# A change to a kernel

A Trainium2 kernel in raw Bass. Each change is traced through the code before it is run; then its result is given, and at the end why.

## The inputs

From the reference program:

~~~python
kernel_name = 'mk_conv_attn_hybrid_d2_conv_nhwc384_r4_b7fde9'
~~~

The reference program's inputs, by name, type and shape:

~~~text
x: float32 [16, 16, 16, 96]
L0_conv_qkv_w: float32 [288, 96]
L0_conv_qkv_b: float32 [288]
L0_conv_proj_w: float32 [96, 96]
L0_conv_proj_b: float32 [96]
L0_conv_logit_scale: float32 [12, 1, 1]
L0_conv_cpb_w1: float32 [128, 2]
L0_conv_cpb_b1: float32 [128]
L0_conv_cpb_w2: float32 [12, 128]
L1_attn_qkv_w: float32 [96, 288]
L1_attn_qkv_b: float32 [288]
L1_attn_proj_w: float32 [96, 96]
L1_attn_proj_b: float32 [96]
L1_attn_gate: float32 [96]
L1_ffn_gate_w: float32 [96, 4]
L1_ffn_gate_b: float32 [4]
L1_ffn_w1: float32 [4, 96, 384]
L1_ffn_b1: float32 [4, 384]
L1_ffn_w2: float32 [4, 384, 96]
L1_ffn_b2: float32 [4, 96]
~~~

## The kernel

This version passes the check below. Parts that the changes do not touch are left out, as marked.

~~~python
from contextlib import ExitStack
import numpy as np
import concourse.bass as bass
from concourse import mybir
F32 = mybir.dt.float32
F16 = mybir.dt.float16
BF16 = mybir.dt.bfloat16
F32R = mybir.dt.float32r
ALU = mybir.AluOpType
ACT = mybir.ActivationFunctionType
AX = mybir.AxisListType
B, HW, C = 16, 16, 96
T = HW * HW
# ... lines 14 to 17 left out
WIN, SHIFT = 8, 4
KEYS = 64
# ... lines 20 to 22 left out
NEAR = QBLOCK + BAND
# ... lines 24 to 34 left out
EXPERTS, TOP, HID = 4, 2, 384
# ... lines 36 to 40 left out
def build(nc, a, out):
    ctx = ExitStack()
    with ctx:
        def sb(name, shape, dt=F32):
            return ctx.enter_context(nc.sbuf_tensor(name, shape, dt))
        def sem(name):
            return ctx.enter_context(nc.semaphore(name))
# ... lines 48 to 69 left out
        band_f = sb("band_f", [P, 2, NEAR])
# ... lines 71 to 90 left out
        score_banks = [ctx.enter_context(nc.psum_tensor(f"score_banks{i}", [P, 2, 512], F32)) for i in range(2)]
        w1_loaded, w2_loaded, experts_loaded = sem("w1_loaded"), sem("w2_loaded"), sem("experts_loaded")
        tables_set, bias_split = sem("tables_set"), sem("bias_split")
        buffers = [attention_buffers(sb, layer) for layer in range(2)]
        s = locals()
        setup = loads_and_tables(nc, sb, sem, a, s)
        layers = [attention(nc, sb, sem, s, layer) for layer in range(2)]
        whole_program(nc, s, setup, layers, experts(nc, sb, sem, s, out))
# ... lines 99 to 120 left out
def set_once_pool(pool, nc, bufs, layer, done):
# ... lines 122 to 131 left out
    for v in vals:
        for g in range(2):
            rows = slice(g * KEYS, (g + 1) * KEYS)
            nc.gpsimd.memset(v[rows, :, :, g * vd + d:g * vd + d + 1], 1.0).then_inc(done, 1)
# ... lines 136 to 145 left out
def first_guess(act, nc, value, log, guess, ready, logged, guessed, part=0):
    act.wait_ge(*ready)
    nc.scalar.activation(log, value, ACT.Ln).then_inc(logged, 1)
    act.wait_ge(logged, part + 1)
    nc.scalar.activation(guess, log, ACT.Exp, scale=-0.5).then_inc(guessed, 1)
# ... lines 151 to 158 left out
def loads_and_tables(nc, sb, sem, a, s):
# ... lines 160 to 164 left out
    NREL = (2 * WIN - 1) ** 2
# ... lines 166 to 176 left out
    cpb_t = sb("cpb_t", [KEYS, NREL])
    cpb_x = sb("cpb_x", [KEYS, WIN, 2 * WIN - 1, WIN])
    bias_f = sb("bias_f", [KEYS, PAIRS0, KEYS])
    bias_k = sb("bias_k", [KEYS, PAIRS0, KEYS])
    slot_tail = sb("slot_tail", [P, 2, 2, SLOT0 - 3 * D0])
    logit = sb("logit", [P, HEADS0])
    col_dram = nc.dram_tensor("col_scratch", (HEADS0, WIN, (2 * WIN - 1) * WIN), F32)
# ... lines 184 to 189 stand in the diff
    cpb_mm, cpb_relu, cpb_exp, cpb_table, table_step = (sem("cpb_mm"), sem("cpb_relu"), sem("cpb_exp"),
                                                        sem("cpb_table"), sem("table_step"))
    col_stored, bias_loaded = sem("col_stored"), sem("bias_loaded")
    key_loaded, factor_set = sem("key_loaded"), sem("factor_set")
    half_set = sem("half_set")
    set_once, group_loaded, w_qkv1_loaded, w_proj1_loaded = (sem("set_once"), sem("group_loaded"),
                                                             sem("w_qkv1_loaded"), sem("w_proj1_loaded"))
    bias_rounded, tails_set = sem("bias_rounded"), sem("tails_set")
    gn_logged, gn_guessed, gn_newton_step = sem("gn_logged"), sem("gn_guessed"), sem("gn_newton_step")
# ... lines 199 to 206 left out
    wsq_ready, wsums_ready, wscale_step, wscale_pow = (sem("wsq_ready"), sem("wsums_ready"), sem("wscale_step"),
                                                       sem("wscale_pow"))
    scale_step, inv_step = sem("scale_step"), sem("inv_step")
    side = 2 * WIN - 1
    def group_sums(part):
        first, end = GROUP_PARTS[part]
        return bank[2 + part][0:C, 0:2 * (end - first)].rearrange("c (a b) -> c a b", a=2)
    def store_columns(eng):
        eng.wait_ge(cpb_table, 1)
        for half in range(2):
# ... lines 217 to 226 stand in the diff
        sp.dma_start(perm[:], a["permutations"]).then_inc(perm_loaded, 16)
        xv = token_pairs(a["x"])
        for i in range(4):
            part = slice(i * B // 4, (i + 1) * B // 4)
            sp.dma_start(x_pairs[:, part, :], xv[:, part, :]).then_inc(x_loaded[i], 16)
        sp.dma_start(s["w_qkv"][0][:], a["w_qkv0"]).then_inc(weights_loaded, 16)
        sp.dma_start(s["w_proj"][0][:], a["w_proj0"]).then_inc(weights_loaded, 16)
# ... lines 234 to 240 stand in the diff
        sp.dma_start(s["w2"][:], a["w2"]).then_inc(s["w2_loaded"], 16)
        sp.dma_start(s["earlier"][:], a["earlier"].partition_broadcast(P)).then_inc(s["experts_loaded"], 16)
    def gpsimd_program(pool):
# ... lines 244 to 250 stand in the diff
        pool.wait_ge(set_once, SET_ONCE)
# ... lines 252 to 257 stand in the diff
    def scalar_program(act):
        act.dma_start(cpb_w1[:], a["cpb_w1"]).then_inc(table_loaded, 16)
        act.dma_start(rel_table[:], a["rel_table"]).then_inc(table_loaded, 16)
        act.dma_start(cpb_w2[:], a["cpb_w2"]).then_inc(table_loaded, 16)
        act.dma_start(group_avg[:], a["group_avg"]).then_inc(group_loaded, 16)
        act.preload_act_table_set("natural_log_exp_and_others")
        act.wait_ge(cpb_mm, 1)
        nc.scalar.activation(cpb_h[:], bank[3][:, 0:2 * NREL], ACT.Relu).then_inc(cpb_relu, 1)
        act.wait_ge(cpb_mm, 2)
        nc.scalar.activation(cpb_e[:], bank[2][0:KEYS, 0:NREL], ACT.Exp, scale=-1.0).then_inc(cpb_exp, 1)
    def scalar_logit(act):
        act.wait_ge(scale_step, 1)
        nc.scalar.activation(logit[:], logit[:], ACT.Exp).then_inc(scale_step, 1)
    def scalar_images(act, images):
        for b in images:
            act.wait_ge(xT_ready, b + 1)
            nc.scalar.activation(xT_all[:, b, :], score_banks[1][0:C, b % 2, 0:T], ACT.Copy).then_inc(xT_copied, 1)
    def scalar_group(act, part):
        u = slice(*GROUP_PARTS[part])
# ... lines 277 to 283 stand in the diff
        act.wait_ge(key_loaded, 16 * WIN)
        keys = bias_k[:].rearrange("k (t r) q -> k r t q", r=2)
        for r in range(2):
            nc.scalar.activation(s["key_factor"][r * KEYS:(r + 1) * KEYS, :, :], keys[:, r], ACT.Exp).then_inc(
                factor_set, 1)
    def tensor_program(pe):
        pe.wait_ge(table_loaded, 16 * 3)
        nc.tensor.matmul(bank[3][:, 0:2 * NREL], cpb_w1[:], rel_table[:], start=True, stop=True).then_inc(cpb_mm, 1)
        pe.wait_ge(perm_loaded, 16)
    def tensor_table(pe):
        pe.wait_ge(cpb_relu, 1)
        for half in range(2):
            rows = slice(half * KEYS // 2, (half + 1) * KEYS // 2)
            last = nc.tensor.matmul(bank[2][rows, 0:NREL], cpb_w2[:, rows], cpb_h[:, half * NREL:(half + 1) * NREL],
# ... lines 298 to 313 left out
        nc.tensor.matmul(group_sums(part), group_avg[:], gn_sum[:, :, slice(*GROUP_PARTS[part])], start=True,
                         stop=True).then_inc(gn_group, 1)
    def tensor_weight_sums(pe):
        pe.wait_ge(wsq_ready, 1)
        nc.tensor.matmul(score_banks[0][:, 0, 0:2 * C], ones97[:], wsq[:], start=True,
                         stop=True).then_inc(wsums_ready, 1)
    def vector_program(v):
# ... lines 321 to 337 stand in the diff
            nc.vector.bn_stats(stats[:, b, :], xT_all[:, b, :]).then_inc(stats_ready, 1)
    def vector_identities(v):
        v.wait_ge(perm_loaded, 16)
        v.tensor_copy(s["ident_bf"][:], ident)
        v.tensor_copy(s["ident_h"][:], ident)
        for part in range(2):
            rows = slice(part * KEYS, (part + 1) * KEYS)
            v.tensor_scalar(s["twice_ident"][rows, :].rearrange("p (w q) -> p w q", w=2),
# ... lines 346 to 351 stand in the diff
                tails_set, 1)
    def vector_weight_squares(v):
        v.wait_ge(w_qkv1_loaded, 16)
        v.tensor_tensor(wsq[:], w_qkv1[0:K1, 0:2 * C], w_qkv1[0:K1, 0:2 * C], ALU.mult).then_inc(wsq_ready, 1)
    def vector_head_scale(v):
        v.wait_ge(scale_step, 2)
        v.memset(head_scale[:, HEADS0:], QK_SCALE0)
        v.tensor_scalar(head_scale[:, 0:HEADS0], logit[:], QK_SCALE0, None, ALU.mult).then_inc(inv_step, 1)
# ... lines 360 to 386 left out
        u = slice(*GROUP_PARTS[part])
        newton_root(v, gn_scale[:, u], gn_var[:, u], gn_guess[:, u], gn_tmp[:, u], gn_guessed, gn_newton_step, part)
        v.scalar_tensor_tensor(gn_shift[:, u], gn_mean[:, u], -1.0, gn_scale[:, u], ALU.mult,
                               ALU.mult).then_inc(s["tables_set"], 1)
        v.wait_ge(s["tables_set"], part + 1)
    def vector_weight_max(v):
        v.wait_ge(wsums_ready, 1)
# ... lines 394 to 399 stand in the diff
        v.wait_ge(wscale_step, 1)
        v.tensor_scalar(wmax[:], wmax[:], float(K1), 1e-30, ALU.mult, ALU.max).then_inc(wscale_step, 1)
    def vector_bias_split(v):
        v.wait_ge(bias_rounded, 1)
        v.tensor_tensor(s["bias_h"][KEYS:P, :], bias_f[:].rearrange("p h j -> p (h j)"), s["bias_h"][0:KEYS, :],
                        ALU.subtract).then_inc(s["bias_split"], 1)
    def key_factor_ready(v):
        v.wait_ge(factor_set, 2)
    def vector_scales(v):
# ... lines 409 to 415 left out
        v.tensor_scalar(exp_scale1[:], exp_scale1[:], float(D1) ** -0.5, None, ALU.mult)
    def tables_ready(eng):
        eng.wait_ge(s["tables_set"], 1)
        eng.wait_ge(set_once, SET_ONCE + 2)
        eng.wait_ge(tails_set, 2)
    def weights_ready(pe):
        pe.wait_ge(weights_loaded, 16 * 2)
    return {"weight_scale": gpsimd_weight_scale, "act_key_factor": scalar_key_factor, "weight_max": vector_weight_max,
            "images_copied": tensor_images_copied, "act_images": scalar_images, "act_group": scalar_group, "act_logit": scalar_logit,
            "pe_images": tensor_images, "pe_table": tensor_table, "pe_group": tensor_group, "pe_weight_sums": tensor_weight_sums,
            "dve_images": vector_images, "dve_group_sums": vector_group_sums, "identities": vector_identities,
# ... lines 427 to 433 stand in the diff
def norm_statistics(v, s, q, part, image_done):
    u, step, P3 = slice(*NORM_PARTS[part]), q["ln_step"], 3 * part
    half, total, dif, var = s["ln_half"][:, u, :], s["ln_sum"][:, u], s["ln_dif"][:, u], s["ln_var"][:, u]
    v.wait_ge(image_done, NORM_PARTS[part][1] // PER_IMAGE)
    v.tensor_tensor(total, half[:, :, 1], half[:, :, 4], ALU.add)
    v.tensor_tensor(dif, half[:, :, 1], half[:, :, 4], ALU.subtract)
    v.tensor_tensor(var, half[:, :, 2], half[:, :, 5], ALU.add).then_inc(step, 1)
# ... lines 441 to 459 left out
def at_least(eng, semaphore, count):
    if not (isinstance(count, int) and count <= 0):
        eng.wait_ge(semaphore, count)
def attention(nc, sb, sem, s, layer):
# ... lines 464 to 471 left out
    half = heads // 2 * keys
# ... lines 473 to 488 left out
    probs = bufs["probs"]
    probsT = sb("probsT" + L, [P, pairs, P])
    rsum = sb("rsum" + L, [P, heads])
    o_tm = sb("o_tm" + L, [P, PER_IMAGE, C])
    xn_tm = sb("xn_tm" + L, [P, PER_IMAGE, C])
    qk_bank, v_bank, t_bank, o_bank = bank
    stackT_ps = t_bank[:].bitcast(F16)
# ... lines 496 to 509 stand in the diff
    def pe_stacks(pe, n, k):
        if on(n + 1):
            at_least(pe, q["stack_ready"], n + 2)
            st = stacks[(k + 1) % len(stacks)][:].rearrange("p h e -> p (h e)")
            for t in range(2 * TILES3):
                last = pe.transpose(stackT_ps[:, t * P:(t + 1) * P], st[:, t * P:(t + 1) * P], ident_h[:])
            last.then_inc(q["stackT_ready"], 1)
    def pe_bias(pe, n, k):
        if on(n):
            at_least(pe, q["probsT_copied_a"], n - 1)
            at_least(pe, q["probsT_copied_b"], n - 1)
            pe.matmul(score_banks[k][:, 0, 0:half], s["twice_ident"][:], s["bias_h"][:], start=True, stop=False,
                      skip_group_check=True)
    def pe_mask(pe, k):
        for g2 in range(2):
            Sg = score_banks[k][:, g2, 0:half]
# ... lines 526 to 528 left out
    def pe_products(pe, k, together):
        S = score_banks[k]
        for t in range(TILES3):
            for g in together:
                g2 = g // 2 if first else g
                rows = slice(slot * g, slot * (g + 1))
                at = (t * 2 + g % 2) * KEYS if first else t * keys
                for w in range(P // qrows):
                    k0 = w * KEYS if first else k * P + w * QBLOCK + FAR
                    last = pe.matmul(S[w * qrows:(w + 1) * qrows, g2, at:at + keys],
                                     qT[rows, t, w * qrows:(w + 1) * qrows], kT[rows, t, k0:k0 + keys],
                                     start=first and g == 2 and t == 0, stop=True, skip_group_check=True)
        return last
    def pe_first_row_groups(pe, n, k):
        if on(n):
            at_least(pe, q["qkT_ready"], n + 1)
            pe_products(pe, k, (0, 2)).then_inc(q["row_group_done"], 1)
    def pe_second_row_groups(pe, n, k):
        if on(n):
            at_least(pe, q["row_group_done"], n + 1)
            pe_products(pe, k, (1, 3)).then_inc(q["scores_ready"], 1)
    def pe_scores(pe, n, b, k):
        if on(n):
            if k == 0 and on(n + 2):
                at_least(pe, q["xnT_ready"], b + 2)
            at_least(pe, q["qkT_ready"], n + 1)
            pe_mask(pe, k)
            pe_products(pe, k, (0, 1)).then_inc(q["scores_ready"], 1)
    def buffer_of(k, odd, ahead):
        return vals[(2 * odd + k + ahead) % len(vals)]
    def pe_values(pe, n, b, k, odd):
        if on(n - 1):
            at_least(pe, q["probsT_copied_a"], n)
            if first:
                at_least(pe, q["probsT_copied_b"], n)
            at_least(pe, q["v_ready"], n)
# ... lines 565 to 569 left out
            for h2 in range(pairs):
                for w in range(P // qrows):
                    rows = slice(w * qrows, (w + 1) * qrows)
                    last = pe.matmul(o_bank[rows, pair_of[h2] * 2 * vd:(pair_of[h2] + 1) * 2 * vd],
                                     probsT[:, h2, rows], buffer_of(k, odd, -1)[:, w, pair_of[h2], :],
                                     start=True, stop=True)
            last.then_inc(q["pv_ready"], 1)
    def pe_project_qk(pe, n, b, k, x):
        if on(n + 2):
            at = halo + k * P
            if k == 0 and (first or not on(n)):
                at_least(pe, q["xnT_ready"], b + 2)
            at_least(pe, q["qk_ready"], n + 2)
            pe.matmul(qk_bank[:, 0:2 * C], x[:, at:at + P], w_qkv[:, 0:2 * C], start=True,
                      stop=True).then_inc(q["qk_proj_ready"], 1)
    def pe_shift(pe, n, k):
        if on(n):
            at_least(pe, q["negmax_ready"], n + 1)
            for g2 in range(2):
                Sg = score_banks[k][:, g2, 0:half].rearrange("p (h j) -> p h j", j=keys)
# ... lines 590 to 592 left out
            last.then_inc(q["shifted_ready"], 1)
    def pe_project_v(pe, u, k, x):
        if on(u):
            at_least(pe, q["v_ready"], u)
# ... lines 597 to 601 left out
            last.then_inc(q["v_proj_ready"], 1)
    def pe_output_transpose(pe, u, b):
        if on(u - 1):
            at_least(pe, q["o_ready"], u)
            to = o_bank[0:C, OT_AT:OT_AT + T]
            if first:
                quarters = to.rearrange("c (i a t) -> c i a t", i=PER_IMAGE, a=4)
                pe.transpose(quarters[:, :, 1:3, :], o_tm[:, 0, :], perm[:, 2, :])
                last = pe.transpose(quarters[:, :, 0:4:3, :], o_tm[:, 1, :], perm[:, 3, :])
            else:
                pairs_of = to.rearrange("c (i k j) -> c k j i", i=PER_IMAGE, k=PER_IMAGE)
# ... lines 613 to 623 left out
    def pe_probs_transpose(pe, u, k):
        if on(u):
            at_least(pe, q["probs_ready"], u + 1)
            for i in range(pairs):
                to = score_banks[k][:, i // TILES3, (i % TILES3) * P:(i % TILES3 + 1) * P]
                last = pe.transpose(to, probs[:, i * P:(i + 1) * P], ident)
            last.then_inc(q["probsT_ready"], 1)
    def pe_step(pe, b, k, odd, between=None):
# ... lines 632 to 655 left out
        if k == 1 and on(n + 3):
            at_least(pe, q["xn_ready"], b + 3)
            for i in range(PER_IMAGE):
                last = pe.transpose(score_banks[0][0:C, i, INPUT_AT:INPUT_AT + P], xn_tm[:, i, :], ident)
            last.then_inc(q["xnT_ps"], 1)
# ... lines 661 to 668 left out
    def act_values(act, n, k, odd):
        if on(n + 1):
            at_least(act, q["v_proj_ready"], n + 2)
            at_least(act, q["pv_ready"], n + 2 - len(vals))
            to = buffer_of(k, odd, 1)
# ... lines 674 to 676 left out
            for rows, windows in ((low, near), (high, far)):
                nc.scalar.activation(to[low, windows, :, 0:d], src[rows, :, :, 0:d], ACT.Copy)
                last = nc.scalar.activation(to[high, windows, :, vd:vd + d], src[rows, :, :, d:2 * d], ACT.Copy)
            last.then_inc(q["v_ready"], 1)
    def act_squares(act, n):
        if on(n + 2):
            at_least(act, q["qk_proj_ready"], n + 3)
            at_least(act, q["sumsq_ready"], n + 2)
            nc.scalar.activation(sq[:], qk_bank[:, 0:2 * C], ACT.Square).then_inc(q["squares_ready"], 1)
    def act_exp(act, n, k):
        if on(n):
            at_least(act, q["shifted_ready"], n + 1)
            if first:
                nc.scalar.activation(probs[:].rearrange("p (g c) -> p g c", g=2), score_banks[k][:, :, 0:half],
                                     ACT.Exp, scale=1.0 / (QK_SCALE0 * QK_SCALE0)).then_inc(q["probs_ready"], 1)
            else:
                nc.scalar.activation(probs[:].rearrange("p (t g j) -> p g t j", g=2, j=KEYS)[:, :, :, FAR:],
                                     score_banks[k][:, :, 0:half].rearrange("p g (t j) -> p g t j", j=keys),
                                     ACT.Exp, scale=s["exp_scale1"][:, 0:1]).then_inc(q["probs_ready"], 1)
    def act_transposed_stacks(act, n, k):
        if on(n + 1):
            at_least(act, q["stackT_ready"], n + 2)
# ... lines 699 to 701 left out
            nc.scalar.activation(kT[:, :, kcol:kcol + P], st[:, TILES3:2 * TILES3, :],
                                 ACT.Copy).then_inc(q["qkT_ready"], 1)
    def act_norm_guess(act, n):
        if on(n + 2):
            at_least(act, q["sumsq_ready"], n + 3)
            at_least(act, q["rnorm_ready"], n + 2)
            nc.scalar.activation(log_sum[:], sumsq[:], ACT.Ln).then_inc(q["log_ready"], 1)
            at_least(act, q["log_ready"], n + 3)
            nc.scalar.activation(guess[:], log_sum[:], ACT.Exp, scale=-0.5).then_inc(q["guess_ready"], 1)
    def act_copy_probs(act, u, k):
        if on(u):
            at_least(act, q["probsT_ready"], u + 1)
            if first:
                nc.scalar.activation(probsT[:, 0:TILES3, :].rearrange("p t e -> p (t e)"),
                                     score_banks[k][:, 0, 0:TILES3 * P], ACT.Copy).then_inc(q["probsT_copied_a"], 1)
            else:
                nc.scalar.activation(probsT[:].rearrange("p t e -> p (t e)"),
                                     score_banks[k][:, 0, 0:TILES3 * P], ACT.Copy).then_inc(q["probsT_copied_a"], 1)
# ... lines 720 to 735 left out
    def dve_max(v, n, k):
        if on(n):
            at_least(v, q["scores_ready"], n + 1)
            v.tensor_reduce(negmax[:].rearrange("p (g h) -> p g h", g=2),
                            score_banks[k][:, :, 0:half].rearrange("p g (h j) -> p g h j", j=keys), AX.X, ALU.max,
                            negate=True).then_inc(q["negmax_ready"], 1)
# ... lines 742 to 769 left out
    def dve_sum_squares(v, n):
        if on(n + 2):
            at_least(v, q["squares_ready"], n + 3)
            v.tensor_reduce(sumsq[:], sq[:].rearrange("p (h e) -> p h e", e=d), AX.X,
                            ALU.add).then_inc(q["squares_summed"], 1)
    def dve_bound_squares(v, n):
        if on(n + 2):
            at_least(v, q["squares_summed"], n + 3)
            v.scalar_tensor_tensor(sumsq[:], sumsq[:], 1e-24, s["inv_scale2"][:], ALU.max,
                                   ALU.mult).then_inc(q["sumsq_ready"], 1)
    def dve_scale(v, n):
        if on(n + 2):
            at_least(v, q["guess_ready"], n + 3)
            v.scalar_tensor_tensor(newton[:], guess[:], -0.5, guess[:], ALU.mult,
                                   ALU.mult).then_inc(q["newton_step"], 1)
            at_least(v, q["newton_step"], 2 * n + 5)
            v.tensor_tensor(newton[:], newton[:], sumsq[:], ALU.mult).then_inc(q["newton_step"], 1)
            at_least(v, q["newton_step"], 2 * n + 6)
            v.scalar_tensor_tensor(rnorm[:], newton[:], 1.5, guess[:], ALU.add,
                                   ALU.mult).then_inc(q["rnorm_ready"], 1)
            at_least(v, q["stack_ready"], n + 2)
            at_least(v, q["rnorm_ready"], n + 3)
            v.tensor_tensor(qk[:], qk_bank[:, 0:2 * C].rearrange("p (h e) -> p h e", e=d),
                            rnorm[:, :, None].to_broadcast([P, 2 * heads, d]), ALU.mult).then_inc(q["qk_ready"], 1)
    def dve_image(v, n, b, odd):
        if on(n + 3):
            at_least(v, q["v_proj_ready"], n + 1)
            v.tensor_scalar(xnT[0:C, odd * T:(odd + 1) * T], s["xT_all"][:, b + 2, :],
                            s["gn_scale"][:, bass.ds(b + 2, 1)], s["gn_shift"][:, bass.ds(b + 2, 1)],
                            ALU.mult, ALU.add).then_inc(q["xnT_ready"], 1)
    def dve_step(v, b, k, odd, between=None):
        n = 2 * b + k
        dve_max(v, n, k)
        if first:
# ... lines 804 to 807 left out
            if on(n - 1):
                at_least(v, q["probsT_ready"], n)
                v.tensor_tensor(probsT[:, TILES3:, :].rearrange("p t (w e) -> p t w e", w=2),
                                score_banks[1 - k][:, 1, 0:TILES3 * P].rearrange("p (t w e) -> p t w e", t=TILES3, w=2),
                                s["key_factor"][:, :, None, :].to_broadcast([P, TILES3, 2, KEYS]),
                                ALU.mult).then_inc(q["probsT_copied_b"], 1)
# ... lines 814 to 822 left out
        if on(n + 2):
            at_least(v, q["stack_ready"], n + 2)
            at_least(v, q["qk_proj_ready"], n + 3)
            v.tensor_tensor(qk[:].rearrange("p (a h) e -> p a (h e)", a=2),
                            qk_bank[:, 0:2 * C].rearrange("p (a e) -> p a e", a=2),
                            s["fac1"][:, :, None].to_broadcast([P, 2, C]), ALU.mult).then_inc(q["qk_ready"], 1)
# ... lines 829 to 831 left out
        if k == 1 and on(n + 3):
            at_least(v, q["v_proj_ready"], n + 3)
            at_least(v, q["xnT_ps"], b + 3)
            v.tensor_copy(xnT[0:C, halo:].rearrange("c (t i) -> c i t", i=PER_IMAGE),
                          score_banks[0][0:C, :, INPUT_AT:INPUT_AT + P]).then_inc(q["xnT_ready"], 1)
# ... lines 837 to 842 left out
    def normalise(v, img):
        at_least(v, q["xnT_ps"], img)
# ... lines 845 to 849 left out
        last.then_inc(q["xn_ready"], 1)
    ahead = 2
    def act_stacks(act, n, k):
        if on(n + ahead):
            stack = stacks[(k + ahead) % len(stacks)]
            at_least(act, q["qk_ready"], n + ahead + 1)
            at_least(act, q["stackT_ready"], n + ahead + 1 - len(stacks))
            nc.scalar.activation(stack[:, heads:, 0:2 * d].rearrange("p h (e d) -> p h e d", d=d),
                                 qk[:, heads:, None, :].to_broadcast([P, heads, 2, d]), ACT.Copy).then_inc(q["k_hi"], 1)
    def pool_step(pool, b, k, odd):
        n = 2 * b + k
        if on(n + ahead):
            stack = stacks[(k + ahead) % len(stacks)]
            at_least(pool, q["qk_ready"], n + ahead + 1)
            at_least(pool, q["stackT_ready"], n + ahead + 1 - len(stacks))
            nc.gpsimd.tensor_tensor(stack[:, 0:heads, 0:3 * d].rearrange("p h (e d) -> p h e d", d=d)[:, :, 0:3:2, :],
                                    qk[:, 0:heads, None, :].to_broadcast([P, heads, 2, d]),
                                    ones[:, 0:1, None, None].to_broadcast([P, heads, 2, d]),
                                    ALU.mult).then_inc(q["q_hi"], 1)
            at_least(pool, q["q_hi"], n + ahead + 1)
            nc.gpsimd.tensor_tensor(stack[:, 0:heads, d:2 * d], qk[:, 0:heads, :], stack[:, 0:heads, 0:d], ALU.subtract)
            at_least(pool, q["k_hi"], n + ahead + 1)
            nc.gpsimd.tensor_tensor(stack[:, heads:, 2 * d:3 * d], qk[:, heads:, :], stack[:, heads:, 0:d],
                                    ALU.subtract).then_inc(q["stack_ready"], 1)
# ... lines 874 to 881 left out
def steps(eng, step, first, end):
    for n in range(first, end):
        step(eng, n // 2, n % 2, n // 2 % 2)
def middle_steps(eng, step):
    with eng.Fori(1, (B - 2) // 2) as i:
        for odd in range(2):
            step(eng, 2 * i + odd, 0, odd)
            step(eng, 2 * i + odd, 1, odd)
def whole_program(nc, s, setup, layers, moe):
# ... lines 891 to 893 left out
    w1_split, w2_split = q0["w1_split"], q0["w2_split"]
    def pe_last_units(pe):
# ... lines 896 to 898 left out
        pe.wait_ge(q1["qk_ready"], N)
# ... lines 900 to 910 left out
        pe.wait_ge(q1["v_ready"], N)
        pe.wait_ge(s["experts_loaded"], 16)
        pe.wait_ge(s["w1_loaded"], 16 * 2)
        moe["pe_gates"](pe, 0)
        a1["pe_probs_transpose"](pe, N - 1, 1)
        moe["pe_gates"](pe, 1)
    with nc.Block() as block:
# ... lines 918 to 923 stand in the diff
            pool.wait_ge(s["w1_loaded"], 16 * 2)
            pool.wait_ge(s["w2_loaded"], 16)
            def pool_middle(pool, b, k, odd):
                a0["pool"](pool, b, k, odd)
                split_weights(nc, s, q0, 2 * b + k)
            middle_steps(pool, pool_middle)
            steps(pool, a0["pool"], N - 4, N - 2)
            pool.wait_ge(w1_split, MIDDLE)
            pool.wait_ge(w2_split, MIDDLE)
            steps(pool, a1["pool"], -3, 4)
            middle_steps(pool, a1["pool"])
            steps(pool, a1["pool"], N - 4, N)
            moe["pool"](pool)
        @block.sync
        def _(sp):
            setup["sync"](sp)
            moe["sync"](sp)
# ... lines 941 to 956 stand in the diff
            a0["dve_bound_squares"](v, -2)
            setup["weight_max"](v)
            a0["dve_scale"](v, -2)
            setup["dve_images"](v, range(7, 10))
            a0["dve_sum_squares"](v, -1)
            a0["dve_bound_squares"](v, -1)
            setup["bias_split"](v)
            a0["dve_image"](v, -1, -1, 1)
            a0["dve_scale"](v, -1)
            setup["dve_images"](v, range(10, 12))
            def last_images():
                setup["dve_images"](v, range(12, B))
# ... lines 969 to 979 left out
            setup["scales"](v)
# ... lines 981 to 1012 left out
            a1["dve_output"](v, N, B)
            moe["dve_count"](v)
            a1["dve_statistics"](v, N, B)
            a1["dve_residual"](v, N + 1, B)
            a1["dve_statistics"](v, N + 2, B + 1)
            moe["dve"](v, lambda: norm_statistics(v, s, qm, 1, q1["stat_ready"]))
        @block.scalar
        def _(act):
# ... lines 1021 to 1029 stand in the diff
            setup["act_images"](act, range(12, 14))
            a0["act_stacks"](act, -2, 0)
            setup["act_bias"](act)
            a0["act_squares"](act, -1)
            setup["act_images"](act, range(14, 15))
            a0["act_norm_guess"](act, -1)
            setup["act_images"](act, range(15, B))
            a0["act_transposed_stacks"](act, -1, 1)
# ... lines 1038 to 1053 left out
            moe["act_inputs"](act, 0)
            a1["act_exp"](act, N - 1, 1)
            moe["act_inputs"](act, 1)
            a1["act_copy_probs"](act, N - 1, 1)
            moe["act"](act)
        @block.tensor
        def _(pe):
# ... lines 1061 to 1069 stand in the diff
            setup["pe_weight_sums"](pe)
            setup["pe_images"](pe, range(12, 14))
            a0["pe"](pe, -1, 1, 1, lambda: setup["pe_images"](pe, range(14, B)))
            setup["images_copied"](pe)
            pe.wait_ge(s["bias_split"], 1)
            a0["pe_bias"](pe, 0, 0)
            steps(pe, a0["pe"], 0, 1)
# ... lines 1077 to 1082 left out
            pe.wait_ge(q0["qk_ready"], N)
            pe.wait_ge(q0["v_ready"], N)
# ... lines 1085 to 1104 left out
def split_weights(nc, s, q, n):
# ... lines 1106 to 1108 left out
    nc.gpsimd.tensor_tensor(s["w1_hi"][:, one], s["w1"][:, one], unit[0:K1, 0:1].to_broadcast([K1, SLICE1]),
                            ALU.mult).then_inc(q["w1_rounded"], 1)
    nc.gpsimd.tensor_tensor(hi[:, two], flat[:, two], unit[:, 0:1].to_broadcast([P, SLICE2]),
                            ALU.mult).then_inc(q["w2_rounded"], 1)
    at_least(nc.gpsimd, q["w1_rounded"], n - 3)
    nc.gpsimd.tensor_tensor(s["w1_lo"][:, one], s["w1"][:, one], s["w1_hi"][:, one],
                            ALU.subtract).then_inc(q["w1_split"], 1)
    at_least(nc.gpsimd, q["w2_rounded"], n - 3)
    nc.gpsimd.tensor_tensor(lo[:, two], flat[:, two], hi[:, two], ALU.subtract).then_inc(q["w2_split"], 1)
def is_chunk(c, number):
    return isinstance(c, int) and c == number
def experts(nc, sb, sem, s, out):
# ... lines 1121 to 1137 left out
    half = B // 2
    spread = [s["xT_all"][:, k * half:(k + 1) * half, :].rearrange("c (u a) (b p) -> c u (a b) p", u=CT, p=P)
# ... lines 1140 to 1154 left out
    names = ("ln_step", "ln_logged", "ln_guessed", "ln_newton_step", "xn_ready", "xn_pool_ready", "xT_ps",
# ... lines 1156 to 1159 left out
    q = {n: sem("moe_" + n) for n in names}
    spread_loaded = [sem(f"moe_spread_loaded{k}") for k in range(2)]
    stored = [sem(f"moe_stored{k}") for k in range(2)]
# ... lines 1163 to 1171 left out
    def pe_inputs(pe, c):
        if c < 2:
            pe.wait_ge(q["xn_ready"], c + 1)
# ... lines 1175 to 1180 left out
    def pe_gates(pe, c):
# ... lines 1182 to 1184 left out
        for j in range(CT):
            u = CT * c + j
            to = g_bank[:, u * EXPERTS:(u + 1) * EXPERTS]
            last = pe.matmul(to, xT[c % 2][:, j * P:(j + 1) * P], w_gate[:], start=True, stop=True)
# ... lines 1189 to 1266 left out
    def normalise(eng, vector, c, done, places=range(CT)):
# ... lines 1268 to 1294 left out
    def count_above(eng, ops, batch):
# ... lines 1296 to 1298 left out
        eng.wait_ge(q["rank_step"], R + 2)
        ops.tensor_tensor(ti, ti, earlier[:, None].to_broadcast([P, n, EXPERTS, EXPERTS]),
                          ALU.mult).then_inc(q["rank_step"], 1)
        eng.wait_ge(q["rank_step"], R + 3)
# ... lines 1303 to 1308 left out
    def dve_select(v, batch):
# ... lines 1310 to 1316 left out
        v.scalar_tensor_tensor(p, rank[:, u, :], float(TOP), p, ALU.is_lt, ALU.mult).then_inc(q["gate_step"], 1)
# ... lines 1318 to 1330 left out
    def dve_gates_T(v, batch):
        first, end = (CT * c for c in BATCHES[batch])
        rows = slice(0, EXPERTS * (end - first))
# ... lines 1334 to 1336 left out
        v.tensor_copy(gates_T[rows, :], out_bank[rows, 0:P]).then_inc(q["gates_T_ready"], 1)
# ... lines 1338 to 1343 left out
    def dve_weigh(v, c, k, e):
# ... lines 1345 to 1350 left out
        to = acc[k] if e == 0 else weighted
        v.scalar_tensor_tensor(to[:].rearrange("c (j p) -> c j p", p=P), y_bank[e % 2].rearrange("c (j p) -> c j p", p=P),
# ... lines 1353 to 1407 left out
    def chunks(eng, step):
        for c in range(4):
            step(eng, c, c % 2)
        with eng.Fori(2, CHUNKS // 2) as cc:
            step(eng, 2 * cc, 0)
            step(eng, 2 * cc + 1, 1)
# ... lines 1414 to 1479 left out
    def normalise_first(v, c, places=range(CT)):
        normalise(v, nc.vector, c, q["xn_ready"], places)
# ... lines 1482 to 1485 left out
def shape_constants():
    i = np.arange(P)
    perms = np.zeros((P, 4, P), np.float32)
# ... lines 1489 to 1491 left out
    perms[i, 1, ((r // WIN * 2 + c // WIN) * KEYS + r % WIN * WIN + c % WIN) // 2] = 1
    w, r, c = i // KEYS, i % KEYS // WIN, i % WIN
    wcol = (w * WIN + c + SHIFT) % HW
    for tile in range(PER_IMAGE):
        j = ((tile * WIN + r + SHIFT) % HW * HW + wcol) // 2
        quarter = j // 32 // 3 if tile else j // 32 - 1
        perms[i, 2 + tile, wcol % 2 * 64 + quarter * 32 + j % 32] = 1
    ch = np.arange(-(WIN - 1), WIN, dtype=np.float32)
    tab = np.stack(np.meshgrid(ch, ch, indexing="ij"), -1) / np.float32(WIN - 1) * np.float32(8)
    tab = np.sign(tab) * np.log2(np.abs(tab) + np.float32(1)) / np.float32(3)
    tab = tab[::-1, ::-1].reshape(-1, 2).astype(np.float32)
    rel = np.concatenate([tab.T, np.ones((1, tab.shape[0]), np.float32)])
    rel = np.concatenate([rel, rel[:, ::-1]], 1)
    region = np.zeros((HW, HW), np.int64)
    cuts = (slice(0, HW - WIN), slice(HW - WIN, HW - SHIFT), slice(HW - SHIFT, HW))
# ... lines 1507 to 1509 left out
    win = region.reshape(2, WIN, 2, WIN).transpose(0, 2, 1, 3).reshape(2, P)
    tail = np.zeros((P, 2, 2, SLOT0 - 3 * D0), np.float32)
# ... lines 1512 to 1517 left out
    back = (QBLOCK + i % QBLOCK)[:, None] - np.arange(KEYS)[None]
    seen = (back >= 0) & (back <= BAND)
    seen = np.stack([seen & ~((i < QBLOCK)[:, None] & (np.arange(KEYS) < QBLOCK)[None]), seen], 1)
    bmask = np.where(seen, 0.0, MASKED).astype(np.float32)[:, :, FAR:]
    group = np.arange(C) // (C // GROUPS)
    gavg = (group[:, None] == group[None]).astype(np.float32) / np.float32(2 * C // GROUPS)
    earlier = (np.arange(EXPERTS)[None] < np.arange(EXPERTS)[:, None]).astype(np.float32)
    return {"permutations": perms, "rel_table": rel, "slot_tail": tail, "band_mask": bmask, "group_avg": gavg,
            "earlier": earlier}
def kernel(x, L0_conv_qkv_w, L0_conv_qkv_b, L0_conv_proj_w, L0_conv_proj_b, L0_conv_logit_scale, L0_conv_cpb_w1,
# ... lines 1528 to 1531 left out
    cat = np.concatenate
    order = [4 * t + 2 * g + r for g in range(2) for t in range(TILES3) for r in range(2)]
    b0 = np.array(L0_conv_qkv_b)
    b0 = cat([b0[:C], np.zeros(C, np.float32), b0[2 * C:]])
    def rows(parts, count=P):
        parts = cat(parts)
        return cat([parts, np.zeros((count - len(parts), parts.shape[1]), np.float32)])
    gate = np.array(L1_attn_gate)[:, None]
    cpb_w2 = np.array(L0_conv_cpb_w2).T[:, order]
    apart = np.zeros((P, KEYS // 2 - PAIRS0), np.float32)
    arrays = {
        "x": np.array(x),
        "w_qkv0": rows([np.array(L0_conv_qkv_w).T, b0[None]]),
        "w_proj0": rows([np.array(L0_conv_proj_w).T, np.array(L0_conv_proj_b)[None]]),
        "w_qkv1": rows([np.array(L1_attn_qkv_w), np.array(L1_attn_qkv_b)[None]]),
        "w_proj1": cat([rows([np.array(L1_attn_proj_w), np.array(L1_attn_proj_b)[None]]), rows([gate])], 1),
        "logit_scale": np.array(L0_conv_logit_scale).reshape(HEADS0),
        "cpb_w1": cat([np.array(L0_conv_cpb_w1).T, np.array(L0_conv_cpb_b1)[None]]),
        "cpb_w2": cat([cpb_w2[:, 0:PAIRS0], apart, cpb_w2[:, PAIRS0:], apart], 1),
        "w1": cat([cat([np.array(L1_ffn_w1).transpose(1, 0, 2).reshape(C, EXPERTS * HID),
                        np.array(L1_ffn_b1).reshape(1, EXPERTS * HID)]),
                   cat([np.array(L1_ffn_gate_w), np.array(L1_ffn_gate_b)[None]]),
                   rows([np.array(L1_ffn_b2).T], K1)], 1),
        "w2": np.array(L1_ffn_w2).reshape(NH, P, C).transpose(1, 0, 2),
# ... lines 1556 to 1559 left out
    for name, value in arrays.items():
        feed["in_" + name] = np.ascontiguousarray(value)
# ... lines 1562 to 1566 left out
~~~

## The check

Each version is built for the chip and then run in the instruction-level simulator with its race detector on. The run must end, and the outputs must be finite and agree with the reference within bounds. A version can fail by a data race, a semaphore race, a deadlock, NaN or inf, wrong values, a read of memory that it has not written, or a refusal by the build. The simulator fills memory that was never written with NaN and refuses most reads of bytes that still belong to an earlier tile.

## Change 1, to the kernel above

~~~diff
--- before.py
+++ after.py
@@ -184,6 +184,7 @@
     x_loaded = [sem(f"x_loaded{i}") for i in range(4)]
     perm_loaded = sem("perm_loaded")
     table_loaded, mask_loaded = sem("table_loaded"), sem("mask_loaded")
+    band_loaded, late_bias_loaded = sem("band_loaded"), sem("late_bias_loaded")
     weights_loaded = sem("weights_loaded")
     xT_ready, xT_copied, stats_ready = sem("xT_ready"), sem("xT_copied"), sem("gn_stats_ready")
     gn_step, gn_group, gn_sums = sem("gn_step"), sem("gn_group"), sem("gn_sums")
@@ -217,10 +218,10 @@
             rows = slice(half * KEYS // 2, half * KEYS // 2 + PAIRS0)
             eng.dma_start(col_dram.ap()[half * PAIRS0:(half + 1) * PAIRS0],
                           cpb_x[rows].rearrange("h i r c -> h i (r c)")).then_inc(col_stored, 16)
-    def load_bias(eng, half, to, loaded):
+    def load_bias(eng, half, to, loaded, rows=range(WIN)):
         eng.wait_ge(col_stored, 16 * 2)
         cols = col_dram.ap()[half * PAIRS0:(half + 1) * PAIRS0].rearrange("h i x -> i h x")
-        for r in range(WIN):
+        for r in rows:
             at = (WIN - 1 - r) * WIN
             eng.dma_start(to[r * WIN:(r + 1) * WIN, :, :], cols[:, :, at:at + KEYS]).then_inc(loaded, 16)
     def sync_program(sp):
@@ -234,7 +235,7 @@
         sp.dma_start(s["w_qkv"][1][:], a["w_qkv1"]).then_inc(w_qkv1_loaded, 16)
         sp.dma_start(s["w_proj_gate"][:], a["w_proj1"]).then_inc(w_proj1_loaded, 16)
         store_columns(sp)
-        load_bias(sp, 0, bias_f, bias_loaded)
+        load_bias(sp, 0, bias_f, bias_loaded, range(0, WIN // 2))
         load_bias(sp, 1, bias_k, key_loaded)
         sp.dma_start(s["w1"][0:C, :], a["w1"][0:C]).then_inc(s["w1_loaded"], 16)
         sp.dma_start(s["w1"][C:K1, :], a["w1"][C:K1]).then_inc(s["w1_loaded"], 16)
@@ -244,7 +245,7 @@
         nc.gpsimd.memset(minus_half[:], -0.5).then_inc(half_set, 1)
         pool.dma_start(logit[:], a["logit_scale"].partition_broadcast(P)).then_inc(mask_loaded, 16)
         pool.dma_start(slot_tail[:], a["slot_tail"]).then_inc(mask_loaded, 16)
-        pool.dma_start(s["band_f"][:], a["band_mask"]).then_inc(mask_loaded, 16)
+        pool.dma_start(s["band_f"][:], a["band_mask"]).then_inc(band_loaded, 16)
         pool.wait_ge(half_set, 1)
         for layer in range(2):
             set_once_pool(pool, nc, s["buffers"][layer], layer, set_once)
@@ -252,6 +253,8 @@
         for k in range(2):
             nc.gpsimd.memset(s["moe_xn"][k][:, :, C:K1], 1.0).then_inc(set_once, 1)
         pool.wait_ge(set_once, SET_ONCE + 2)
+    def gpsimd_bias(pool):
+        load_bias(pool, 0, bias_f, late_bias_loaded, range(WIN // 2, WIN))
     def gpsimd_weight_scale(pool):
         pool.wait_ge(wscale_step, 2)
         nc.gpsimd.tensor_tensor(fac1[:], wmax[:], minus_half[:, 0:2], ALU.pow).then_inc(wscale_pow, 1)
@@ -277,7 +280,8 @@
         first_guess(act, nc, gn_var[:, u], gn_log[:, u], gn_guess[:, u], (gn_step, 5 * part + 5), gn_logged, gn_guessed,
                     part)
     def scalar_bias(act):
-        act.wait_ge(bias_loaded, 16 * WIN)
+        act.wait_ge(bias_loaded, 16 * (WIN // 2))
+        act.wait_ge(late_bias_loaded, 16 * (WIN // 2))
         nc.scalar.activation(s["bias_h"][0:KEYS, :], bias_f[:].rearrange("p h j -> p (h j)"),
                              ACT.Copy).then_inc(bias_rounded, 1)
     def scalar_key_factor(act):
@@ -321,17 +325,19 @@
         v.memset(ones97[:], 1.0)
         for layer in range(2):
             set_once_vector(v, s["buffers"][layer], layer)
+    def vector_table_sum(v):
         v.wait_ge(cpb_exp, 1)
         v.tensor_scalar(cpb_e[:], cpb_e[:], 1.0, None, ALU.add).then_inc(table_step, 1)
+        v.tensor_scalar(logit[:], logit[:], float(np.log(100.0)), None, ALU.min).then_inc(scale_step, 1)
+    def vector_table_reciprocal(v):
         v.wait_ge(table_step, 1)
         v.reciprocal(cpb_t[:], cpb_e[:]).then_inc(table_step, 1)
+    def vector_table_spread(v):
         whole = cpb_t[:]
         windows = bass.AP(tensor=whole.tensor, offset=whole.offset + WIN - 1,
                           ap=[list(whole.ap[0]), [-1, WIN], [side, side], [1, WIN]])
         v.wait_ge(table_step, 2)
         v.tensor_scalar(cpb_x[:], windows, 16.0, None, ALU.mult).then_inc(cpb_table, 1)
-        v.wait_ge(mask_loaded, 16 * 3)
-        v.tensor_scalar(logit[:], logit[:], float(np.log(100.0)), None, ALU.min).then_inc(scale_step, 1)
     def vector_images(v, images):
         for b in images:
             v.wait_ge(xT_copied, b + 1)
@@ -346,6 +352,7 @@
                             perm[rows, 0, None, rows].to_broadcast([KEYS, 2, KEYS]), QK_SCALE0 * QK_SCALE0, None,
                             ALU.mult)
     def vector_tails(v):
+        v.wait_ge(mask_loaded, 16 * 2)
         for k in range(2):
             tail = s["buffers"][0]["stacks"][k][:, :, 3 * D0:].rearrange("p (a h) e -> p a h e", a=2)
             v.tensor_copy(tail, slot_tail[:, k, :, None, :].to_broadcast([P, 2, HEADS0, SLOT0 - 3 * D0])).then_inc(
@@ -394,6 +401,7 @@
         v.tensor_reduce(wmax[:], score_banks[0][:, 0, 0:2 * C].rearrange("p (a c) -> p a c", a=2), AX.X,
                         ALU.max).then_inc(wscale_step, 1)
     def vector_second_attention(v):
+        v.wait_ge(band_loaded, 16)
         v.tensor_copy(s["band"][:], s["band_f"][:])
         v.wait_ge(w_proj1_loaded, 16)
         v.tensor_scalar(s["w_proj"][1][0:C, :], s["w_proj"][1][0:C, :], s["gate_vec"], None, ALU.mult)
@@ -427,7 +435,8 @@
             "tails": vector_tails, "weight_squares": vector_weight_squares, "head_scale": vector_head_scale,
             "dve_group_variance": vector_group_variance, "dve_group_root": vector_group_root,
             "sync": sync_program, "pool": gpsimd_program, "act": scalar_program, "pe": tensor_program,
-            "dve": vector_program, "act_bias": scalar_bias, "bias_split": vector_bias_split, "scales": vector_scales,
+            "dve": vector_program, "table_sum": vector_table_sum, "table_reciprocal": vector_table_reciprocal,
+            "table_spread": vector_table_spread, "pool_bias": gpsimd_bias, "act_bias": scalar_bias, "bias_split": vector_bias_split, "scales": vector_scales,
             "second_attention": vector_second_attention, "key_factor_ready": key_factor_ready, "tables_ready": tables_ready, "weights_ready": weights_ready}
 GROUP_PARTS = ((0, 4), (4, B))
 NORM_PARTS = ((0, UNITS - 4 * PER_IMAGE), (UNITS - 4 * PER_IMAGE, UNITS))
@@ -496,14 +505,13 @@
     OT_AT = 128
     INPUT_AT = TILES3 * KEYS
     pair_of = [2 * (i % TILES3) + i // TILES3 for i in range(pairs)] if first else list(range(pairs))
-    names = ("xn_ready", "xnT_ps", "xnT_ready", "qk_proj_ready", "v_proj_ready", "squares_ready", "squares_summed",
-             "sumsq_ready", "log_ready", "guess_ready", "newton_step", "rnorm_ready", "qk_ready", "q_hi", "k_hi",
-             "stack_ready", "stackT_ready", "qkT_ready", "v_ready", "row_group_done", "scores_ready",
-             "negmax_ready", "shifted_ready", "probs_ready", "probsT_ready", "probsT_copied_a", "probsT_copied_b",
+    names = ("xn_ready", "xnT_ps", "xnT_ready", "qk_proj_ready", "v_proj_ready", "qk_ready", "q_hi", "k_hi",
+             "stack_ready", "stackT_ready", "qkT_ready", "v_ready", "scores_ready", "negmax_ready", "shifted_ready", "probs_ready", "probsT_ready", "probsT_copied_a", "probsT_copied_b",
              "pv_ready", "rsum_ready", "o_ready", "oT_ready", "oT_copied", "proj_out_ready", "x_ready",
              "stat_ready", "ln_step", "ln_logged", "ln_guessed", "ln_newton_step")
     if first:
-        names += ("w1_split", "w2_split", "w1_rounded", "w2_rounded")
+        names += ("squares_ready", "squares_summed", "sumsq_ready", "log_ready", "guess_ready", "newton_step",
+                  "rnorm_ready", "row_group_done", "w1_split", "w2_split", "w1_rounded", "w2_rounded")
     q = {n: sem(n + L) for n in names}
     def on(n):
         return not isinstance(n, int) or 0 <= n < UNITS
@@ -918,6 +926,7 @@
         @block.gpsimd
         def _(pool):
             setup["pool"](pool)
+            setup["pool_bias"](pool)
             setup["tables_ready"](pool)
             steps(pool, a0["pool"], -2, 4)
             setup["weight_scale"](pool)
@@ -941,16 +950,19 @@
         @block.vector
         def _(v):
             setup["dve"](v)
+            setup["identities"](v)
+            setup["tails"](v)
+            setup["table_sum"](v)
             setup["dve_images"](v, range(0, 4))
             setup["dve_group_sums"](v, 0)
-            setup["identities"](v)
-            setup["dve_images"](v, range(4, 5))
+            setup["table_reciprocal"](v)
             setup["dve_group_variance"](v, 0)
-            setup["tails"](v)
-            setup["weight_squares"](v)
+            setup["table_spread"](v)
             setup["dve_group_root"](v, 0)
             setup["tables_ready"](v)
             steps(v, a0["dve"], -3, -2)
+            setup["weight_squares"](v)
+            setup["dve_images"](v, range(4, 5))
             setup["head_scale"](v)
             setup["dve_images"](v, range(5, 7))
             a0["dve_sum_squares"](v, -2)
@@ -1021,9 +1033,9 @@
             setup["act"](act)
             setup["act_images"](act, range(0, 5))
             setup["act_logit"](act)
-            setup["act_images"](act, range(5, 10))
+            setup["act_images"](act, range(5, 9))
             setup["act_group"](act, 0)
-            setup["act_images"](act, range(10, 12))
+            setup["act_images"](act, range(9, 12))
             setup["tables_ready"](act)
             a0["act_squares"](act, -2)
             a0["act_norm_guess"](act, -2)
@@ -1061,9 +1073,9 @@
             setup["pe"](pe)
             setup["pe_images"](pe, range(0, 2))
             setup["pe_table"](pe)
-            setup["pe_images"](pe, range(2, 9))
+            setup["pe_images"](pe, range(2, 7))
             setup["pe_group"](pe, 0)
-            setup["pe_images"](pe, range(9, 12))
+            setup["pe_images"](pe, range(7, 12))
             setup["tables_ready"](pe)
             setup["weights_ready"](pe)
             steps(pe, a0["pe"], -2, -1)
~~~

### Trace

1. The hunks in order:
- New semaphores `band_loaded` and `late_bias_loaded`.
- `load_bias` takes `rows`; on sync it loads `bias_f` only for r = 0..3.
- The `band_f` load now increments `band_loaded`.
- New `gpsimd_bias` loads `bias_f` for r = 4..7 on the Pool queue.
- `scalar_bias` waits for 64 on each of two semaphores.
- `vector_program` is cut into `vector_table_sum`, `_reciprocal` and `_spread`; the clamp of `logit` moves into the first, and the wait `mask_loaded` 48 goes.
- `vector_tails` gains a wait for `mask_loaded` 32; `vector_second_attention` gains one for `band_loaded` 16.
- The setup dictionary gains names.
- Eight per-layer semaphores become first-layer only.
- Pool calls `pool_bias` before `tables_ready`.
- Vector order changes: identities, tails and table_sum first, weight_squares and image 4 later.
- ACT image ranges become 5..8 and 9..11; PE ranges become 2..6 and 7..11, with `pe_group` 0 between them.

2. `bias_f` is [64, PAIRS0, 64]. With WIN = 8, r = 0..3 fills partitions 0..31 from sync and r = 4..7 fills 32..63 from Pool. Together they cover all 64, with no overlap. Column offsets (7-r)*8 run from 56 to 0, and at+64 is at most 120 = 15*8, inside `col_dram`. The data is F32 on both sides, so no cast is involved.

3. Can either bias wait be met early? `bias_loaded` gets 4*16 = 64 and `late_bias_loaded` gets 64. Each wait asks for its full total, so all four DMAs must have landed. The Trainium skill's DMA page says only the full increment proves landing, and warns about intermediate values when DMAs share a semaphore; waiting for the total avoids that. The key half still runs `range(WIN)`, giving 128 for `key_loaded`. `vector_bias_split` waits `bias_rounded`, which follows both waits on ACT.

4. Does Pool read `col_dram` before it is written? `load_bias` starts with `eng.wait_ge(col_stored, 16 * 2)`. Two stores on sync give exactly 32, after `cpb_table` 1. Pool therefore waits for both stores to land.

5. Can Pool's new wait form a cycle? Pool waits `col_stored`, which needs sync's store, which needs `cpb_table` from `table_spread` on Vector. Before that, Vector needs perm (sync), mask 32 (issued by Pool at its start), `cpb_exp` (ACT), images 0..3 and `gn_group` 1 (PE). Pool owes the logit and slot_tail DMAs and the memsets, all issued before `pool_bias`. `tables_ready` asks `set_once` SET_ONCE+2, also earlier on Pool. Sync reaches `store_columns` after plain loads. No edge comes back to Pool.

6. Vector, ACT and PE traced together. PE: the first cpb matmul, images 0 and 1, then table (needs `cpb_relu`), then `cpb_mm` 2. ACT: Relu, Exp, then images 0..4. Vector: identities, tails, `table_sum` on `cpb_exp` 1, then images 0..3. PE images 2..6 alternate `score_banks[1]` halves and need earlier ACT copies; the exact wait in `tensor_images` is left out. Assuming a reuse distance of two, image 6 needs copy 5 (image 4), which ACT makes without PE's group matmul.

7. ACT `act_logit` waits `scale_step` 1. Vector increments it in `table_sum`, before any image statistic, so ACT is not held by a Vector wait on a later image. PE then does `pe_group` 0, which needs the sums from images 0..3 only. ACT images 5..8 need PE 7 and 8, which come after that group matmul and do not depend on ACT's `act_group`. ACT then waits `gn_step` 5 from `group_variance` 0, whose input is the `gn_group` matmul. Vector `group_root` waits `gn_guessed` 1, which ACT gives. Vector sets `tables_set` 1, ACT runs images 9..11 and PE finishes 11. The middle of the prologue closes.

8. Bank 2 holds both the table result read by ACT Exp (`bank[2][0:KEYS, 0:NREL]`) and group 0's sums. `pe_group` 0 is now earlier. It needs the Vector sums of images 0..3, which wait `xT_copied` 4, and ACT makes those copies after the Exp. Its queue is strict FIFO by the Trainium skill's PSUM page. Vector also waited `cpb_exp`. The write is ordered after the read.

9. Late prologue. `weight_squares` now follows `steps(v, a0["dve"], -3, -2)`. At n = -3, b = -2, k = 1, only image work at n+3 = 0 is on; `dve_image` waits `v_proj_ready` -2, which `at_least` skips. Then `w_qkv1_loaded` 16, which sync issued before its column work. `pe_weight_sums` waits `wsq_ready` 1 after PE step -2, and nothing Vector needs before `weight_squares` comes from after that PE wait. `dve_images` 4 waits `xT_copied` 5, and `head_scale` waits `scale_step` 2 from ACT after images 0..4. Good.

10. `logit` and `slot_tail`: `mask_loaded` now totals 32, and the wait 32 is in `tails`, which runs before `table_sum`. So the clamp reads landed data even though `table_sum` has no wait of its own for it. `band_f` is read only behind `band_loaded` 16 among the printed lines. A waiter on `mask_loaded` 48 in an omitted part cannot be ruled out, but every printed one is updated.

11. Vector same-engine hazards, which the Trainium skill's Vector page warns are not covered by DRAIN. `cpb_e` is written with `table_step` 1, waited for before `reciprocal`. `cpb_t` gives `table_step` 2, waited for before the spread. `cpb_x` gives `cpb_table` 1, waited for by the store. `logit` goes to ACT through `scale_step` 1 and returns at 2. The statistics of image 4 still follow `group_sums` 0, so the order of `stats_ready` counts 1..4 then 5 is unchanged.

12. Identities and tails moved ahead. `ident_h`, `ident_bf` and `twice_ident` carry no increment; PE meets them through `tables_set` 1 and `tails_set` 2, both from later Vector work. Tails write columns from 3*D0 of the stacks. Pool writes 0:3d and ACT 0:2d, so they stay disjoint. Does `set_once_vector` touch the tail columns just before? Its body is left out; tails write every column of that region themselves.

13. The removed layer-1 semaphores: `squares_ready`, `squares_summed`, `sumsq_ready`, `log_ready`, `guess_ready`, `newton_step` and `rnorm_ready` appear in the functions for squares and scale; the printed calls are all on `a0`, and layer 1 scales by `fac1` without them. `row_group_done` is used only by the two row-group functions, while `pe_scores` calls `pe_products` with (0, 1) and signals `scores_ready`. Names are looked up only when such a function runs. Eight go and two come, so the semaphore count falls by six.

14. Range coverage: PE 0-1, 2-6, 7-11, then 12-13; ACT 0-4, 5-8, 9-11, then 12-13; Vector 0-3, 4, 5-6, then 7 on. No image is missed or doubled.

15. Weighing. No fault was found. The riskiest new access is Pool's half load of `bias_f`; it closes by `act.wait_ge(late_bias_loaded, 16 * (WIN // 2))` and, on the read side, by the `col_stored` 32 wait. What remains is in omitted lines: another waiter on `mask_loaded`, a layer-1 use of a removed name, or a hazard inside `set_once_vector`. The forecast is a pass.

Verdict before the run: it passes the check (chance of passing: 88 in 100).

### Result

The version passed the check. It also gave the right result on a Trainium2 chip.

## Why change 1 passed

A near version failed with a data race:

~~~text
RaceCondition: Single-core race (core 0)
READ(slot_tail) without proper synchronization with prior op WRITE(slot_tail) that updates mask_loaded to 32, but this READ only waited on mask_loaded >= 0. The prior op is SDMA packets on SWDGE queue 0 (qPoolDynamic) engines 0,1,2,3,4,5,6,7,8,9,10,11,12,13,14,15 (#1 on engine 0).
Prior Instruction I-54 :  PL DMACopy out=[dt.float32@slot_tail_set:[[32, 128], [1, 32]]] in=[dt.float32@in_slot_tail_set:[[32, 128], [1, 32]]] queue=qPoolDynamic mode=Copy oob_is_err=True cce_op=AluOpType.bypass single_packet=False ant_dge_precooked=False  update:S[mask_loaded]+=16
[cut]
~~~

From that version to this one (the hunks that bear on the fault; 4 others are left out):

~~~diff
--- before.py
+++ after.py
@@ -245,5 +246,5 @@
         pool.dma_start(logit[:], a["logit_scale"].partition_broadcast(P)).then_inc(mask_loaded, 16)
         pool.dma_start(slot_tail[:], a["slot_tail"]).then_inc(mask_loaded, 16)
-        pool.dma_start(s["band_f"][:], a["band_mask"]).then_inc(mask_loaded, 16)
+        pool.dma_start(s["band_f"][:], a["band_mask"]).then_inc(band_loaded, 16)
         pool.wait_ge(half_set, 1)
         for layer in range(2):
@@ -327,5 +329,4 @@
         v.wait_ge(cpb_exp, 1)
         v.tensor_scalar(cpb_e[:], cpb_e[:], 1.0, None, ALU.add).then_inc(table_step, 1)
-        v.wait_ge(mask_loaded, 16 * 3)
         v.tensor_scalar(logit[:], logit[:], float(np.log(100.0)), None, ALU.min).then_inc(scale_step, 1)
     def vector_table_reciprocal(v):
@@ -352,4 +353,5 @@
                             ALU.mult)
     def vector_tails(v):
+        v.wait_ge(mask_loaded, 16 * 2)
         for k in range(2):
             tail = s["buffers"][0]["stacks"][k][:, :, 3 * D0:].rearrange("p (a h) e -> p a h e", a=2)
@@ -400,4 +402,5 @@
                         ALU.max).then_inc(wscale_step, 1)
     def vector_second_attention(v):
+        v.wait_ge(band_loaded, 16)
         v.tensor_copy(s["band"][:], s["band_f"][:])
         v.wait_ge(w_proj1_loaded, 16)
~~~

The easiest place to break was the Vector prologue. The change drops `v.wait_ge(mask_loaded, 16 * 3)` and moves the tails ahead of the clamp of `logit`, so `vector_tails` becomes the first Vector reader of Pool-loaded data. The new first line of that function, `v.wait_ge(mask_loaded, 16 * 2)`, keeps it right. `mask_loaded` now counts only the `logit` and `slot_tail` loads, 16 each, so 32 is its full total and both have landed. `table_sum` follows on the same queue and its clamp of `logit` is covered by that wait. `band_f` has its own `band_loaded`, waited for before `s["band_f"]` is copied.

The near version had no wait in `vector_tails`; its `v.wait_ge(mask_loaded, 16 * 3)` stood later, in `vector_table_sum`. The message names exactly this: a READ of `slot_tail` that "only waited on mask_loaded >= 0" against the Pool DMA that brings the semaphore to 32. In the kernel before the change the 48 wait stood in `vector_program`, just before the clamp of `logit` that ends it, ahead of `setup["tails"]`.

The deciding rule, from the message and the DMA page of the Trainium skill: a reader that nothing else orders after the load must wait for the full count of the load. Four hunks between the two versions are left out, so the print does not show what else differed, and the message names only `slot_tail`.

The trace in hindsight. The forecast was right. Step 10 decided it: the 32 wait in `tails` runs before `table_sum` and is the full total. Steps 3 and 4 rightly close the split bias load.

Step 9 says "only image work at n+3 = 0 is on", and the printed lines agree: at n = -3 `on(n + 3)` is true, while `on(n)` and `on(n + 2)` are off. Further calls in `dve_step` are left out, so "only" could not be fully checked.

Steps 6, 9 and 12 rest on left-out lines: the wait in `tensor_images`, parts of `dve_step`, and `set_once_vector`. Step 13 rests on printed calls alone. The pass settles, for the simulator, the doubts of step 15: no needed wait of 48 and no missing name.

To carry over. When a block that reads DMA-loaded data is moved ahead of the wait that covered it, check that a wait for the full semaphore total now stands before the first read, and recount that total when a load moves to another semaphore.
